# A change to a kernel

A Trainium2 kernel in raw Bass. Each change is traced through the code before it is run; then its result is given, and at the end why.

## The inputs

The reference program's inputs, by name, type and shape:

~~~text
x: float32 [64, 32, 512]
cond_128: float32 [64, 128]
fside_S_0: float32 [32]
L0_cond_W0: float32 [128, 128]
L0_cond_b0: float32 [128]
L0_cond_W1: float32 [128, 128]
L0_cond_b1: float32 [128]
L0_cond_W2: float32 [128, 8]
L0_cond_b2: float32 [8]
L0_cond_weight: float32 [8, 32, 32, 1]
L0_cond_bias_k: float32 [8, 32]
L0_attn_Wq: float32 [512, 512]
L0_attn_Wkv: float32 [512, 32]
L0_attn_Wo: float32 [512, 512]
L0_cond2_weight: float32 [32, 8, 9]
L0_cond2_c_weight: float32 [32, 128]
L0_ffn_W_org: float32 [512, 512]
L0_ffn_lora_down: float32 [8, 512, 64]
L0_ffn_lora_up: float32 [8, 64, 512]
L0_ffn_lora_keys: float32 [8, 128]
L0_ffn_Wq: float32 [128, 512]
~~~

## The kernel

This version passes the check below. Parts that the changes do not touch are left out, as marked.

~~~python
import concourse.bass as bass
from concourse import mybir
from contextlib import ExitStack
F32 = mybir.dt.float32
F32R = mybir.dt.float32r
ALU = mybir.AluOpType
ACT = mybir.ActivationFunctionType
AX = mybir.AxisListType
P = 128
BATCH, SEQ, DIM = 64, 32, 512
TOK = BATCH * SEQ
GROUPS = 8
GT = TOK // GROUPS
GB = GT // SEQ
NQ = GT // P
PH = DIM // P
HEADS, HD = 32, 16
HC = P // HD
PAIRS = GB // 2
EXPERTS, RANK = 8, 64
# ... lines 21 to 28 stand in the diff
        out[name] = (at, at + n)
        at += n
    return out, at
START_AT, START_N = columns(START)
KEEP_AT, KEEP_N = columns(KEEP)
WEIGHTS = ["wq", "wo", "wd", "worg", "wu"]
def build(nc, x_d, start_d, keep_d, kvc_d, w_d, swap_d, out_d):
    ctx = ExitStack()
    with ctx:
        def sb(name, shape, dt=F32):
            return ctx.enter_context(nc.sbuf_tensor(name, shape, dt))
        def sem(name):
            return ctx.enter_context(nc.semaphore(name))
        W = {n: sb(n, [P, 2, PH, DIM], F32R) for n in WEIGHTS}
        wkv = sb("wkv", [P, 2, PH, 4, 2 * HD], F32R)
        wconv = sb("wconv", [P, 2, 3, P], F32R)
        keep = sb("keep", [P, KEEP_N])
        c1_y = sb("c1_y", [P, 2, PH, GT], F32R)
# ... lines 47 to 53 stand in the diff
        x1 = sb("x1", [P, NQ, DIM])
# ... lines 55 to 61 stand in the diff
        mix_hl = sb("mix_hl", [P, 2, NQ, SEQ], F32R)
        smx = sb("smx", [P, PAIRS, 2 * HC])
        ssum = sb("ssum", [P, PAIRS, 2 * HC])
        srec = sb("srec", [P, PAIRS, 2 * HC])
        ysum = sb("ysum", [P, PH, GB])
        co = sb("co", [P, 4, GB * EXPERTS])
# ... lines 68 to 75 left out
        def st(name):
            a, b = START_AT[name]
            return start[:, a:b]
        def kp(name):
            a, b = KEEP_AT[name]
# ... lines 81 to 98 stand in the diff
        k_spread = sem("k_spread")
        xph_in = [sem(f"xph_in{q}") for q in range(NQ)]
        out_done = [sem(f"out_done{q}") for q in range(NQ)]
        zeroed = sem("zeroed")
# ... lines 103 to 109 stand in the diff
        x_hi, x_lo = sem("x_hi"), sem("x_lo")
        c1_mm, c1_t, c1_hi, c1_lo = sem("c1_mm"), sem("c1_t"), sem("c1_hi"), sem("c1_lo")
        kv_mm, kv_t, kv_hi, kv_lo, v_tr, v_ready = (sem("kv_mm"), sem("kv_t"), sem("kv_hi"), sem("kv_lo"),
                                                    sem("v_tr"), sem("v_ready"))
        q_mm, q_hi, q_lo = sem("q_mm"), sem("q_hi"), sem("q_lo")
        s_mm, s_bias, s_max, s_sub, s_exp, s_sum, s_rec, s_norm, s_tr, p_hi, p_lo = (
            sem("s_mm"), sem("s_bias"), sem("s_max"), sem("s_sub"), sem("s_exp"), sem("s_sum"),
            sem("s_rec"), sem("s_norm"), sem("s_tr"), sem("p_hi"), sem("p_lo"))
# ... lines 118 to 124 stand in the diff
        swap_out = [sem(f"swap_out{q}") for q in range(NQ)]
        swap_rows = [swap_d[q].rearrange("t i m j -> (i m) t j") for q in range(NQ)]
# ... lines 127 to 142 left out
        def _(sp):
            sp.dma_start(start[:, 0:START_N], start_d).then_inc(start_in, 16)
            sp.dma_start(xin[:].rearrange("p (q c) -> p q c", q=NQ), x_g[:, 0]).then_inc(x_in, 16)
            sp.dma_start(keep[:], keep_d).then_inc(keep_in, 16)
            sp.dma_start(tmp[:, 0, :], kvc_d).then_inc(kvc_in, 16)
            def load_weight(n):
                prev = [m for m in range(n) if slot_of(m) == slot_of(n)]
                if prev:
                    sp.wait_ge(w_hi, prev[-1] + 1)
# ... lines 152 to 157 stand in the diff
            def load_x1(g, q):
                sp.dma_start(x1[:, q, :], x_g[:, bass.ds(g, 1), q].squeeze(1)).then_inc(x1_in[q], 16)
            def by_phase(b):
                for q in range(NQ):
                    sp.wait_ge(x1_add, NQ * b + q + 1)
                    sp.dma_start(swap_rows[q], x1[:, q, :].rearrange("p (t j) -> p t j", t=PH)).then_inc(swap_out[q], 16)
                for q in range(NQ):
                    sp.wait_ge(swap_out[q], 16 * (b + 1))
                    sp.dma_start(xin[:, q * DIM:(q + 1) * DIM], swap_cols[q]).then_inc(xph_in[q], 16)
            def store(b, last):
                for q in range(NQ):
                    sp.wait_ge(out_add, NQ * b + q + 1)
                    sp.dma_start(out_g[:, bass.ds(b, 1), q].squeeze(1), x1[:, q, :]).then_inc(out_done[q], 16)
                for q in range(NQ):
                    sp.wait_ge(out_done[q], 16 * (b + 1))
                    if not last:
                        load_x1(b + 1, q)
# ... lines 175 to 180 stand in the diff
            sp.wait_ge(w_hi, NW)
            sp.wait_ge(w_lo, NW)
            for q in range(NQ):
# ... lines 184 to 194 stand in the diff
        @block.tensor
        def _(pe):
            def split_mm(out, a_hi, a_lo, b_hi, b_lo, first, last):
                pe.matmul(out, a_hi, b_hi, start=first, stop=False)
# ... lines 199 to 228 stand in the diff
                pe.wait_ge(mix_ready, g + 1)
                for k in range(2):
                    for t in range(2 * k, 2 * k + 2):
                        for q in range(NQ):
                            at = (t % 2) * GT + q * P
                            xs = [q_x[:, s, q * DIM + t * P:q * DIM + (t + 1) * P] for s in (HI, LO)]
                            ms = [mixd[:, s, q].rearrange("p a b -> p (a b)") for s in (HI, LO)]
                            mm = split_mm(feat[k][:, at:at + P], xs[HI], xs[LO], ms[HI], ms[LO], True, True)
                    mm.then_inc(c1_mm, 1)
            def kv_and_q(g):
                pe.wait_ge(kvc_hi, 1)
                pe.wait_ge(kvc_lo, 1)
                for t in range(PH):
# ... lines 242 to 245 left out
                    mm = split_mm(small[:, 0:GT], ws[HI], ws[LO], c1_y[:, HI, t, :], c1_y[:, LO, t, :],
# ... lines 247 to 250 left out
                for c in range(PH):
                    for t in range(PH):
                        ws = [W["wq"][:, s, t, c * P:(c + 1) * P] for s in (HI, LO)]
                        at = (c % 2) * GT
                        mm = split_mm(feat[c // 2][:, at:at + GT], ws[HI], ws[LO],
# ... lines 256 to 258 left out
            def scores(g, p):
                if p == 0:
                    pe.wait_ge(q_hi, 2 * (g + 1))
                    pe.wait_ge(q_lo, 2 * (g + 1))
                    pe.wait_ge(k_spread, 16 * HC * (g + 1))
                if p >= 2:
                    pe.wait_ge(s_bias, PAIRS * g + p - 1)
                for b in (2 * p, 2 * p + 1):
                    qs = [q_x[:, s, b * P:(b + 1) * P] for s in (HI, LO)]
                    ks = [kdiag[:, s, :, b * SEQ:(b + 1) * SEQ] for s in (HI, LO)]
                    at = (b % 2) * GT
                    mm = split_mm(sc[p % 2][:, at:at + GT], qs[HI], qs[LO], ks[HI], ks[LO], True, True)
                mm.then_inc(s_mm, 1)
            def attend(b):
                pe.wait_ge(v_ready, b + 1)
                for q in range(NQ):
                    pe.wait_ge(p_hi, PAIRS * b + 2 * q + 2)
# ... lines 276 to 300 stand in the diff
                for q in range(NQ):
                    pe.wait_ge(xph_hi, NQ * b + q + 1)
                    pe.wait_ge(xph_lo, NQ * b + q + 1)
# ... lines 304 to 316 stand in the diff
                    mm = pe.matmul(small[:, 0:GB], kp("wq2")[:, t * P:(t + 1) * P], ysum[:, t, :],
                                   start=(t == 0), stop=(t == PH - 1))
                mm.then_inc(co_mm, 1)
# ... lines 320 to 323 left out
            def lora_down(b, k):
# ... lines 325 to 328 left out
                for e in (2 * k, 2 * k + 1):
                    for t in range(PH):
                        ws = [W["wd"][:, s, t, e * P:(e + 1) * P] for s in (HI, LO)]
                        at = (e % 2) * GT
                        mm = split_mm(feat[k][:, at:at + GT], ws[HI], ws[LO],
                                      c1_y[:, HI, t, :], c1_y[:, LO, t, :], t == 0, t == PH - 1)
                mm.then_inc(h_mm, 1)
            def base(q):
                if q == 0:
                    pe.wait_ge(w_hi, 4 * PH)
# ... lines 339 to 345 stand in the diff
                pe.wait_ge(w_lo, 5 * PH)
                pe.wait_ge(h_hi, 2 * (b + 1))
                pe.wait_ge(h_lo, 2 * (b + 1))
# ... lines 349 to 355 stand in the diff
            mix(0)
# ... lines 357 to 363 left out
            with pe.Fori(1, GROUPS) as g:
# ... lines 365 to 367 left out
                kv_and_q(g)
# ... lines 369 to 380 stand in the diff
            b = GROUPS - 1
# ... lines 382 to 387 stand in the diff
            lora_down(b, 1)
# ... lines 389 to 392 left out
        def _(act):
            def copy(out, in_):
                return act.activation(out, in_, ACT.Copy)
# ... lines 396 to 398 left out
            act.activation(hmlp[:, 1, :], small[:, 0:BATCH], ACT.Gelu, bias=st("b1")).then_inc(mlp_act, 1)
            def split_weight(n):
                act.wait_ge(stage_in[slot_of(n)], 16 * stage_count(n))
                copy(W[WEIGHTS[n // PH]][:, HI, n % PH, :], stage(n)).then_inc(w_hi, 1)
            def x_split(g):
                act.wait_ge(x_in, 16 * (g + 1))
# ... lines 405 to 411 stand in the diff
                    copy(c1_y[:, HI, 2 * k:2 * k + 2, :].rearrange("p a b -> p (a b)"),
                         tmp[:, k, :]).then_inc(c1_hi, 1)
            def kvq_split(g):
                act.wait_ge(kv_t, g + 1)
# ... lines 416 to 433 stand in the diff
            def probs_split(g, p):
                act.wait_ge(s_tr, PAIRS * g + p + 1)
                copy(probsT[:, HI, 2 * p:2 * p + 2].rearrange("p a b c -> p (a b c)"),
                     soft[:, 3 + p % 2, :]).then_inc(p_hi, 1)
# ... lines 438 to 445 stand in the diff
                    copy(xphase[:, HI, 4 * q:4 * q + 4, 1:P + 1],
# ... lines 447 to 455 stand in the diff
                               scale=1.0 / (SEQ * 128.0 ** 0.5)).then_inc(co_exp, 1)
            def h_split(b):
                for k in range(2):
                    act.wait_ge(h_t, 2 * b + k + 1)
                    copy(o_h[:, HI, 2 * k:2 * k + 2, :].rearrange("p a b -> p (a b)"),
                         tmp[:, k, :]).then_inc(h_hi, 1)
# ... lines 462 to 491 left out
            with act.Fori(1, GROUPS - 1) as g:
                o_split(g - 1)
# ... lines 494 to 508 stand in the diff
            g = GROUPS - 1
            o_split(g - 1)
# ... lines 511 to 525 stand in the diff
            xph_split(g)
            y_split(g)
            coef_exp(g)
            h_split(g)
        @block.gpsimd
        def _(pool):
# ... lines 532 to 538 stand in the diff
                pool.wait_ge(w_lo, n)
                w = W[WEIGHTS[n // PH]]
                lo_of(w[:, LO, n % PH, :], stage(n), w[:, HI, n % PH, :]).then_inc(w_lo, 1)
            def x_split(g):
                pool.wait_ge(x_hi, g + 1)
                for q in range(NQ):
                    sl = slice(q * DIM, (q + 1) * DIM)
                    lo_of(q_x[:, LO, sl], xin[:, sl], q_x[:, HI, sl]).then_inc(x_lo, 1)
            def mix_product(g):
                for q in range(NQ):
                    last = pool.tensor_tensor(
# ... lines 550 to 561 left out
            def c1_split(g):
                for k in range(2):
                    pool.wait_ge(c1_hi, 2 * g + k + 1)
                    sl = [c1_y[:, s, 2 * k:2 * k + 2, :].rearrange("p a b -> p (a b)") for s in (HI, LO)]
                    lo_of(sl[LO], tmp[:, k, :], sl[HI]).then_inc(c1_lo, 1)
            def v_spread(g):
# ... lines 568 to 574 stand in the diff
                    ALU.mult).then_inc(v_ready, 1)
            def heads(ap):
                return ap.rearrange("p (h k) -> p h k", k=SEQ)
# ... lines 578 to 582 left out
            def s_normalize(g, p):
                pool.wait_ge(s_rec, PAIRS * g + p + 1)
                s = heads(soft[:, p % 3, :])
                pool.tensor_tensor(s, s, srec[:, p, :].unsqueeze(2).to_broadcast((P, 2 * HC, SEQ)),
                                   ALU.mult).then_inc(s_norm, 1)
            def xph_split(b):
                for q in range(NQ):
                    pool.wait_ge(xph_hi, NQ * b + q + 1)
# ... lines 591 to 602 stand in the diff
                    sl = [o_h[:, s, 2 * k:2 * k + 2, :].rearrange("p a b -> p (a b)") for s in (HI, LO)]
                    lo_of(sl[LO], tmp[:, k, :], sl[HI]).then_inc(h_lo, 1)
            pool.wait_ge(kvc_hi, 1)
            lo_of(wkv[:, LO], kv_in.unsqueeze(2).to_broadcast((P, PH, 4, 2 * HD)), wkv[:, HI])
            lo_of(wconv[:, LO].rearrange("p a b -> p (a b)"), tmp[:, 0, 128:512],
                  wconv[:, HI].rearrange("p a b -> p (a b)")).then_inc(kvc_lo, 1)
# ... lines 609 to 640 left out
            def body(g, last):
# ... lines 642 to 656 stand in the diff
                    mix_product(g + 1).then_inc(mix_prod, 1)
                    x_split(g + 1)
                    mix_diag(g + 1)
            with pool.Fori(1, GROUPS - 1) as g:
                body(g, False)
# ... lines 662 to 700 stand in the diff
            dve.wait_ge(mlp_mm, 3)
            dve.tensor_tensor(lg[:, 0:MIX], small[0:B, 0:MIX], st("b2")[0:B, :], add).then_inc(mixs_dve, 1)
            dve.wait_ge(mixs_dve, 1)
            dve.tensor_reduce(lg[:, 16:17], lg[:, 0:MIX], AX.X, ALU.max).then_inc(mixs_dve, 1)
# ... lines 705 to 721 left out
            def mix_reduce(g, first):
# ... lines 723 to 729 left out
                dve.tensor_copy(mix_hl[:, HI], mix_a[:]).then_inc(mix_split, 1)
# ... lines 731 to 737 stand in the diff
                    mix_att[:, q:q + 1, :].to_broadcast((P, SEQ, MIX)),
                    keep_bank[:].rearrange("p (o k) -> p o k", k=MIX), mult)
            last.then_inc(mix_prod, 1)
            dve.tensor_tensor(diag_att.rearrange("p (q k) -> p q k", k=MIX), mix_att[:],
                              st("kdiag").unsqueeze(1).to_broadcast((P, NB4, MIX)), mult).then_inc(mixs_dve, 1)
            mix_reduce(0, True)
# ... lines 744 to 751 stand in the diff
                for k in range(2):
                    if first:
# ... lines 754 to 760 stand in the diff
                dve.wait_ge(kv_mm, g + 1)
                dve.tensor_scalar(kvt, small[:, 0:GT], kp("kvscale"), None, mult).then_inc(kv_t, 1)
                dve.wait_ge(kv_hi, g + 1)
                dve.tensor_tensor(kv_hl[:, LO, :], kvt, kv_hl[:, HI, :].bitcast(F32), sub).then_inc(kv_lo, 1)
                dve.wait_ge(kv_lo, g + 1)
                dve.transpose(vnat, kv_hl.bitcast(F32).rearrange("p s n -> p (s n)")).then_inc(v_tr, 1)
# ... lines 767 to 773 stand in the diff
                dve.wait_ge(s_mm, n + 1)
                if p == 3:
                    dve.wait_ge(s_tr, n - 2)
# ... lines 777 to 783 stand in the diff
            def s_total(g, p):
                n = PAIRS * g + p
                dve.wait_ge(s_exp, n + 1)
                dve.tensor_reduce(ssum[:, p, :], heads(soft[:, p % 3, :]), AX.X, add).then_inc(s_sum, 1)
                dve.wait_ge(s_sum, n + 1)
                dve.reciprocal(srec[:, p, :], ssum[:, p, :]).then_inc(s_rec, 1)
            def s_transpose(g, p, first):
                n = PAIRS * g + p
                dve.wait_ge(s_norm, n + 1)
                if not first or p >= 2:
                    dve.wait_ge(p_lo, n - 1)
                dve.transpose(soft[:, 3 + p % 2, :], soft[:, p % 3, :]).then_inc(s_tr, 1)
            def probs_rest(g, p):
                dve.wait_ge(p_hi, PAIRS * g + p + 1)
                sl = [probsT[:, s, 2 * p:2 * p + 2].rearrange("p a b c -> p (a b c)") for s in (HI, LO)]
# ... lines 799 to 827 stand in the diff
                dve.tensor_copy(co[:, 0, 0:GB], small[:, 0:GB]).then_inc(co_dve, 1)
                dve.wait_ge(co_dve, CO * b + 1)
                dve.tensor_tensor(co[:, 1, :].rearrange("p (b e) -> p b e", e=EXPERTS),
                                  co[:, 0, 0:GB].unsqueeze(2).to_broadcast((P, GB, EXPERTS)),
                                  kp("keysT").unsqueeze(1).to_broadcast((P, GB, EXPERTS)), mult)\
# ... lines 833 to 843 left out
            def coef_3(b):
# ... lines 845 to 854 left out
                dve.tensor_scalar(coef[:, 0], pairs[:, :, :, 0], kp("even"), None, mult).then_inc(co_dve, 1)
                dve.wait_ge(co_dve, CO * b + 8)
                dve.scalar_tensor_tensor(out=coef[:, 1], in0=pairs[:, :, :, 1], scalar=kp("odd"),
                                         in1=coef[:, 0], op0=mult, op1=add).then_inc(co_dve, 1)
            def hidden(b):
# ... lines 860 to 870 stand in the diff
            def out_residual(b):
# ... lines 872 to 878 stand in the diff
            s_biased(0, 0, True)
            s_biased(0, 1, True)
            s_total(0, 0)
            s_biased(0, 2, True)
            s_total(0, 1)
# ... lines 884 to 895 left out
            def body(g, last):
# ... lines 897 to 900 left out
                q_rest(g)
# ... lines 902 to 918 stand in the diff
                s_transpose(g, 2, False)
                s_transpose(g, 3, False)
# ... lines 921 to 925 left out
            with dve.Fori(1, GROUPS - 1) as g:
                body(g, False)
            body(GROUPS - 1, True)
            b = GROUPS - 1
# ... lines 930 to 935 stand in the diff
            hidden(b)
            out_residual(b)
def kernel(**inputs):
    import numpy as np
# ... lines 940 to 944 left out
    def by_phase(rows):
        return rows.reshape(J, PH, -1)
    def cols_by_phase(m):
        return m.reshape(m.shape[0], J, PH).transpose(0, 2, 1).reshape(m.shape[0], DIM)
    def spread_rows(m, n=P):
        return np.broadcast_to(m.reshape(1, -1), (n, m.size))
    x = a["x"].reshape(BATCH // 4, 4, SEQ, DIM).transpose(0, 2, 1, 3).reshape(TOK, DIM)
    x = np.ascontiguousarray(cols_by_phase(x))
    wo = a["L0_attn_Wo"].reshape(4, 2, 4, HD, DIM).transpose(1, 0, 3, 2, 4)
# ... lines 954 to 965 left out
    wconv = np.zeros((PH, SEQ, 3, PH, SEQ), f32)
# ... lines 967 to 978 left out
    alibi = slopes.reshape(4, 1, HC, 1) * far[None, :, None, :]
    alibi = np.where((far <= 0)[None, :, None, :], alibi, f32(-1e30)).astype(f32).reshape(P, HC * SEQ)
# ... lines 981 to 986 left out
    qmask = np.zeros((P, BATCH // 4), f32)
    qmask[0:BATCH] = np.arange(BATCH)[:, None] // 4 == np.arange(BATCH // 4)[None, :]
    start = dict(
        sel=sel, qmask=qmask, condT=a["cond_128"].T, w0=a["L0_cond_W0"], w1=a["L0_cond_W1"], w2=a["L0_cond_W2"],
        b0=a["L0_cond_b0"].reshape(P, 1), b1=a["L0_cond_b1"].reshape(P, 1), b2=spread_rows(a["L0_cond_b2"]),
# ... lines 992 to 1005 stand in the diff
        "keep": np.concatenate([keep[n] for n in KEEP], axis=1),
        "kvc": kvc, **weights,
    }
    arrays = {f"in_{k}": np.ascontiguousarray(v) for k, v in arrays.items()}
# ... lines 1010 to 1018 left out
~~~

## The check

Each version is built for the chip and then run in the instruction-level simulator with its race detector on. The run must end, and the outputs must be finite and agree with the reference within bounds. A version can fail by a data race, a semaphore race, a deadlock, NaN or inf, wrong values, a read of memory that it has not written, or a refusal by the build. The simulator fills memory that was never written with NaN and refuses most reads of bytes that still belong to an earlier tile. The race detector takes semaphore waits and drains, with what follows from them, as order. Queue order serves between TensorE's matmuls and transposes, except in the row-tile case below; on another engine it does not order a compute instruction's write after an earlier compute instruction's read, whatever the distance. It also counts as data races, when nothing orders them, two engines on one PSUM bank and 32-partition quadrant, reads included; two matmuls from different row tiles of one tiling mode into one bank and quadrant; and two Pool instructions in which different Q7 cores both read or both write the same 16 partitions, the cores being counted from each operand's start partition. A wait on an engine's compute instruction covers its earlier compute instructions. Most reads of SBUF or PSUM bytes last written under another tensor's name are refused, padding included.

## Change 1, to the kernel above

~~~diff
--- before.py
+++ after.py
@@ -21,8 +21,8 @@
 MIX = 8
 HI, LO = 0, 1
 START = dict(sel=128, qmask=16, condT=64, w0=128, w1=128, w2=8, b0=1, b1=1, b2=8, bank_bias=128, bank_w=256, kdiag=8,
-             cwT=32, fside=32)
-KEEP = dict(alibi=256, kvscale=1, quad=4, lane=4, even=1, odd=1, keysT=8, wq2=512, ones=128)
+             cwT=128, fside=1)
+KEEP = dict(alibi=256, kvscale=1, quad=4, lane=4, even=1, odd=1, keysT=8, wq2=512, ones=128, ident=128)
 def columns(pack):
     at, out = 0, {}
     for name, n in pack.items():
@@ -47,7 +47,7 @@
         o_h = sb("o_h", [P, 2, PH, GT], F32R)
         q_x = sb("q_x", [P, 2, PH * GT], F32R)
         kdiag = sb("kdiag", [P, 2, HC, GT], F32R)
-        vdiag = sb("vdiag", [P, 2 * GB * P + 64], F32R)
+        vdiag = sb("vdiag", [P, 2, GB, 2, 4, HD], F32R)
         probsT = sb("probsT", [P, 2, GB, HC, SEQ], F32R)
         xphase = sb("xphase", [P, 2, GB, P + 2], F32R)
         xin = sb("xin", [P, NQ * DIM])
@@ -55,7 +55,7 @@
         tmp = sb("tmp", [P, 2, DIM])
         soft = sb("soft", [P, 5, DIM])
         aggb = sb("aggb", [P, TOK])
-        ctxb = sb("ctxb", [P, TOK])
+        ctxb = sb("ctxb", [P, BATCH])
         mixd = sb("mixd", [P, 2, NQ, 4, SEQ], F32R)
         mix_att = sb("mix_att", [P, BATCH // 4, MIX])
         mix_a = sb("mix_a", [P, NQ, SEQ])
@@ -81,18 +81,29 @@
             return keep[:, a:b]
         def q_half(s, k):
             return q_x[:, s, :].rearrange("p (b c s) -> p b c s", b=GB, c=PH)[:, :, 2 * k:2 * k + 2, :]
+        def av_part(half, q):
+            return avbank[q][0:64].rearrange("p a (b h s) -> p (a b) h s", b=2, h=HC)[:, :, 4 * half:4 * half + 4]
+        def o_part(s, half, q):
+            return o_h[64 * half:64 * half + 64, s, :, q * P:(q + 1) * P].rearrange("p h (s b) -> p b h s", b=4)
+        def yt_view(q):
+            return ytbank[q].rearrange("p (b t o) -> p b t o", b=4, t=PH)
+        def y_part(s, q):
+            return c1_y[:, s, :, q * P:(q + 1) * P].rearrange("p t (o b) -> p b t o", b=4)
         ones = kp("ones")
         kvt = tmp[:, 0, 0:GT]
         kv_hl = soft[:, 3, :].bitcast(F32R).rearrange("p (s n) -> p s n", s=2)
         vnat = tmp[:, 1, :]
         kv_in = tmp[:, 0, 0:128].rearrange("p (t n) -> p t n", t=PH)
-        bank = {n: ctx.enter_context(nc.psum_tensor(n, [P, DIM], F32))
-                for n in ["feat0", "feat1", "sc0", "sc1", "row0", "row1", "conv", "small"]}
-        feat = [bank["feat0"], bank["feat1"]]
-        sc = [bank["sc0"], bank["sc1"]]
-        row = [bank["row0"], bank["row1"]]
-        ybank = [bank["conv"], bank["feat0"]]
-        small = bank["small"]
+        def pb(name, banks=1):
+            return ctx.enter_context(nc.psum_tensor(name, [P, banks, DIM], F32))
+        feat, score, aux = pb("feat", 2), pb("score", 2), pb("aux", 2)
+        rows = [pb(f"rows{q}") for q in range(NQ)]
+        feat, sc = [feat[:, k, :] for k in range(2)], [score[:, k, :] for k in range(2)]
+        row = [r[:, 0, :] for r in rows]
+        small = aux[:, 1, :]
+        ybank = [aux[:, 0, :], feat[0]]
+        ytbank = [feat[1], aux[:, 0, :]]
+        avbank = [score, aux]
         start_in, keep_in, kvc_in = sem("start_in"), sem("keep_in"), sem("kvc_in")
         stage_in = [sem(f"stage_in{u}") for u in range(3)]
         x_in, x1_in = sem("x_in"), [sem(f"x1_in{q}") for q in range(NQ)]
@@ -103,7 +114,7 @@
         w_hi, w_lo, kvc_hi, kvc_lo = sem("w_hi"), sem("w_lo"), sem("kvc_hi"), sem("kvc_lo")
         mlp_mm, mlp_act, mixs_dve, mixs_exp, bank_kept = (sem("mlp_mm"), sem("mlp_act"), sem("mixs_dve"),
                                                           sem("mixs_exp"), sem("bank_kept"))
-        ctx_outer, ctx_mm, ctx_done = sem("ctx_outer"), sem("ctx_mm"), sem("ctx_done")
+        ctx_mm, ctx_done = sem("ctx_mm"), sem("ctx_done")
         agg_outer, agg_mm, agg_done = sem("agg_outer"), sem("agg_mm"), sem("agg_done")
         mix_prod, mix_red, mix_split, mix_ready = (sem("mix_prod"), sem("mix_red"), sem("mix_split"),
                                                    sem("mix_ready"))
@@ -118,7 +129,7 @@
         av_mm, o_hi, o_lo = sem("av_mm"), sem("o_hi"), sem("o_lo")
         wo_mm, x1_add = sem("wo_mm"), sem("x1_add")
         xph_hi, xph_lo = sem("xph_hi"), sem("xph_lo")
-        y_mm, y_t, y_sum, y_hi, y_lo = sem("y_mm"), sem("y_t"), sem("y_sum"), sem("y_hi"), sem("y_lo")
+        y_mm, y_t, yt_mm, y_sum, y_hi, y_lo = sem("y_mm"), sem("y_t"), sem("yt_mm"), sem("y_sum"), sem("y_hi"), sem("y_lo")
         co_mm, co_dve, co_exp = sem("co_mm"), sem("co_dve"), sem("co_exp")
         h_mm, h_t, h_hi, h_lo = sem("h_mm"), sem("h_t"), sem("h_hi"), sem("h_lo")
         out_mm, out_add = sem("out_mm"), sem("out_add")
@@ -152,6 +163,15 @@
                     sp.wait_ge(w_lo, prev[-1] + 1)
                 name, c = WEIGHTS[n // PH], n % PH
                 sp.dma_start(stage(n), w_d[name][:, c * DIM:(c + 1) * DIM]).then_inc(stage_in[slot_of(n)], 16)
+            def spread_k(g):
+                if type(g) is int and g == 0:
+                    sp.wait_ge(zeroed, 3)
+                sp.wait_ge(kv_hi, g + 1)
+                sp.wait_ge(kv_lo, g + 1)
+                for h in range(HC):
+                    src = 32 * (h % 4)
+                    sp.dma_start(kdiag[HD * h:HD * (h + 1), :, h, :].bitcast(F32),
+                                 kv_hl[src:src + HD, :, :].bitcast(F32)).then_inc(k_spread, 16)
             def load_x(g):
                 sp.dma_start(xin[:].rearrange("p (q c) -> p q c", q=NQ),
                              x_g[:, bass.ds(g, 1)].squeeze(1)).then_inc(x_in, 16)
@@ -175,6 +195,7 @@
             for n in range(NW):
                 load_weight(n)
                 if n == 11:
+                    spread_k(0)
                     sp.wait_ge(x_hi, 1)
                     sp.wait_ge(x_lo, NQ)
                     load_x(1)
@@ -184,11 +205,13 @@
                 load_x1(0, q)
             with sp.Fori(1, GROUPS - 1) as g:
                 by_phase(g - 1)
+                spread_k(g)
                 sp.wait_ge(xph_hi, NQ * g)
                 sp.wait_ge(xph_lo, NQ * g)
                 load_x(g + 1)
                 store(g - 1, False)
             by_phase(GROUPS - 2)
+            spread_k(GROUPS - 1)
             store(GROUPS - 2, False)
             by_phase(GROUPS - 1)
             store(GROUPS - 1, True)
@@ -199,30 +222,24 @@
                 pe.matmul(out, a_hi, b_lo, start=False, stop=False)
                 return pe.matmul(out, a_lo, b_hi, start=False, stop=last)
             pe.wait_ge(zeroed, 3)
-            def ctx_part(c):
-                pe.wait_ge(ctx_outer, c + 1)
-                pe.matmul(sc[c % 2][:], ones, soft[:, c % 2, :], start=True, stop=True).then_inc(ctx_mm, 1)
             pe.wait_ge(start_in, 16)
             pe.matmul(small[:, 0:BATCH], st("w0"), st("condT"), start=True, stop=True).then_inc(mlp_mm, 1)
-            pe.wait_ge(keep_in, 16)
-            ctx_part(0)
-            ctx_part(1)
+            pe.matmul(sc[0][:, 0:BATCH], st("cwT"), st("condT"), start=True, stop=True).then_inc(ctx_mm, 1)
             pe.wait_ge(mlp_act, 1)
             pe.matmul(small[:, 0:BATCH], st("w1"), hmlp[:, 0, :], start=True, stop=True).then_inc(mlp_mm, 1)
             pe.wait_ge(mlp_act, 2)
             pe.matmul(small[0:BATCH, 0:MIX], hmlp[:, 1, :], st("w2"), start=True, stop=True).then_inc(mlp_mm, 1)
-            for c in range(2, 4):
-                pe.wait_ge(ctx_done, c - 1)
-                ctx_part(c)
             pe.wait_ge(mixs_dve, 7)
             pe.matmul(small[:, 0:NB4 * MIX], st("sel")[0:BATCH, :], diag_att[0:BATCH, :],
                       start=True, stop=True).then_inc(mlp_mm, 1)
             def agg_part(c):
                 pe.wait_ge(agg_outer, c + 1)
-                pe.wait_ge(ctx_done, 3 + c % 2)
+                if c == 0:
+                    pe.wait_ge(keep_in, 16)
+                    pe.wait_ge(ctx_done, 1)
                 if c >= 2:
                     pe.wait_ge(agg_done, c - 1)
-                pe.matmul(sc[c % 2][:], ones, soft[:, c % 2, :], start=True, stop=True).then_inc(agg_mm, 1)
+                pe.matmul(sc[c % 2], ones, soft[:, c % 2, :], start=True, stop=True).then_inc(agg_mm, 1)
             def mix(g):
                 pe.wait_ge(x_hi, g + 1)
                 pe.wait_ge(x_lo, NQ * (g + 1))
@@ -276,25 +293,20 @@
                     pe.wait_ge(p_lo, PAIRS * b + 2 * q + 2)
                     for m in range(4):
                         n = 4 * q + m
-                        for half in range(2):
-                            vs = []
-                            for s in (HI, LO):
-                                at = (s * GB + n) * P + (64 if half == 0 else 0)
-                                vs.append(vdiag[:, at:at + P])
-                            ps = [probsT[:, s, n, 4 * half:4 * half + 4, :].rearrange("p a b -> p (a b)")
-                                  for s in (HI, LO)]
-                            mm = split_mm(sc[q][:, m * P:(m + 1) * P], vs[HI], vs[LO], ps[HI], ps[LO],
-                                          half == 0, half == 1)
+                        vs = [vdiag[:, s, n].rearrange("p z c d -> p (z c d)") for s in (HI, LO)]
+                        ps = [probsT[:, s, n].rearrange("p a b -> p (a b)") for s in (HI, LO)]
+                        mm = split_mm(avbank[q][:, m // 2, m % 2 * GT:(m % 2 + 1) * GT],
+                                      vs[HI], vs[LO], ps[HI], ps[LO], True, True)
                     mm.then_inc(av_mm, 1)
             def out_proj(b):
                 pe.wait_ge(w_hi, 2 * PH)
                 pe.wait_ge(w_lo, 2 * PH)
                 for q in range(NQ):
-                    pe.wait_ge(o_hi, NQ * b + q + 1)
-                    pe.wait_ge(o_lo, NQ * b + q + 1)
+                    pe.wait_ge(o_hi, 2 * (NQ * b + q + 1))
+                    pe.wait_ge(o_lo, 2 * (NQ * b + q + 1))
                     for c in range(PH):
                         os = [o_h[:, s, c, q * P:(q + 1) * P] for s in (HI, LO)]
-                        mm = split_mm(row[q][:], os[HI], os[LO], W["wo"][:, HI, c, :], W["wo"][:, LO, c, :],
+                        mm = split_mm(row[q], os[HI], os[LO], W["wo"][:, HI, c, :], W["wo"][:, LO, c, :],
                                       c == 0, c == PH - 1)
                     mm.then_inc(wo_mm, 1)
             def conv(b, with_front):
@@ -304,13 +316,19 @@
                     if q == 1 and with_front:
                         pe.wait_ge(q_hi, 2 * (b + 1) + 1)
                         pe.wait_ge(q_lo, 2 * (b + 1) + 1)
+                    for k in range(3):
+                        xs = [xphase[:, s, 4 * q:4 * q + 4, k:k + P] for s in (HI, LO)]
+                        mm = split_mm(ybank[q], wconv[:, HI, k, :], wconv[:, LO, k, :], xs[HI], xs[LO],
+                                      k == 0, k == 2)
+                    mm.then_inc(y_mm, 1)
+            def transpose_y(b, with_front):
+                for q in range(NQ):
+                    pe.wait_ge(y_t, NQ * b + q + 1)
+                    if q == 0 and with_front:
+                        pe.wait_ge(q_lo, 2 * (b + 1) + 2)
                     for m in range(4):
-                        n = 4 * q + m
-                        for k in range(3):
-                            xs = [xphase[:, s, n, k:k + P] for s in (HI, LO)]
-                            mm = split_mm(ybank[q][:, m * P:(m + 1) * P], xs[HI], xs[LO],
-                                          wconv[:, HI, k, :], wconv[:, LO, k, :], k == 0, k == 2)
-                    mm.then_inc(y_mm, 1)
+                        mm = pe.transpose(ytbank[q][:, m * P:(m + 1) * P], tmp[:, q, m * P:(m + 1) * P], kp("ident"))
+                    mm.then_inc(yt_mm, 1)
             def coef_query(b):
                 pe.wait_ge(y_sum, NQ * (b + 1))
                 for t in range(PH):
@@ -339,7 +357,7 @@
                     pe.wait_ge(w_lo, 4 * PH)
                 for t in range(PH):
                     ys = [c1_y[:, s, t, q * P:(q + 1) * P] for s in (HI, LO)]
-                    split_mm(row[q][:], ys[HI], ys[LO], W["worg"][:, HI, t, :], W["worg"][:, LO, t, :],
+                    split_mm(row[q], ys[HI], ys[LO], W["worg"][:, HI, t, :], W["worg"][:, LO, t, :],
                              t == 0, False)
             def lora_up(b):
                 pe.wait_ge(w_hi, 5 * PH)
@@ -349,7 +367,7 @@
                 for q in range(NQ):
                     for e in range(PH):
                         hs = [o_h[:, s, e, q * P:(q + 1) * P] for s in (HI, LO)]
-                        mm = split_mm(row[q][:], hs[HI], hs[LO], W["wu"][:, HI, e, :], W["wu"][:, LO, e, :],
+                        mm = split_mm(row[q], hs[HI], hs[LO], W["wu"][:, HI, e, :], W["wu"][:, LO, e, :],
                                       False, e == PH - 1)
                     mm.then_inc(out_mm, 1)
             agg_part(0)
@@ -369,12 +387,13 @@
                 conv(g - 1, True)
                 scores(g, 0)
                 scores(g, 1)
+                transpose_y(g - 1, True)
+                scores(g, 2)
+                scores(g, 3)
                 coef_query(g - 1)
                 lora_down(g - 1, 0)
                 coef_scores(g - 1)
-                scores(g, 2)
                 lora_down(g - 1, 1)
-                scores(g, 3)
                 base(0)
                 base(1)
                 lora_up(g - 1)
@@ -382,6 +401,7 @@
             attend(b)
             out_proj(b)
             conv(b, False)
+            transpose_y(b, False)
             coef_query(b)
             lora_down(b, 0)
             coef_scores(b)
@@ -405,7 +425,7 @@
                 copy(q_x[:, HI, :], xin[:]).then_inc(x_hi, 1)
             def aggb_copy(c):
                 act.wait_ge(agg_mm, c + 1)
-                copy(aggb[:, c * DIM:(c + 1) * DIM], sc[c % 2][:]).then_inc(agg_done, 1)
+                copy(aggb[:, c * DIM:(c + 1) * DIM], sc[c % 2]).then_inc(agg_done, 1)
             def c1_split(g):
                 for k in range(2):
                     act.wait_ge(c1_t, 2 * g + k + 1)
@@ -416,18 +436,7 @@
                 copy(kv_hl[:, HI, :], kvt).then_inc(kv_hi, 1)
                 for k in range(2):
                     act.wait_ge(q_mm, 2 * g + k + 1)
-                    if k == 1:
-                        spread_k(g)
-                    copy(q_half(HI, k), feat[k][:].rearrange("p (c b s) -> p b c s", c=2, b=GB)).then_inc(q_hi, 1)
-            def spread_k(g):
-                if type(g) is int and g == 0:
-                    act.wait_ge(zeroed, 3)
-                act.wait_ge(kv_hi, g + 1)
-                act.wait_ge(kv_lo, g + 1)
-                for h in range(HC):
-                    src = 32 * (h % 4)
-                    act.dma_start(kdiag[HD * h:HD * (h + 1), :, h, :].bitcast(F32),
-                                 kv_hl[src:src + HD, :, :].bitcast(F32)).then_inc(k_spread, 16)
+                    copy(q_half(HI, k), feat[k].rearrange("p (c b s) -> p b c s", c=2, b=GB)).then_inc(q_hi, 1)
             def exp(g, p):
                 act.wait_ge(s_sub, PAIRS * g + p + 1)
                 act.activation(soft[:, p % 3, :], soft[:, p % 3, :], ACT.Exp).then_inc(s_exp, 1)
@@ -438,8 +447,8 @@
             def o_split(b):
                 for q in range(NQ):
                     act.wait_ge(av_mm, NQ * b + q + 1)
-                    copy(o_h[:, HI, :, q * P:(q + 1) * P].rearrange("p h (s b) -> p b h s", b=4),
-                         sc[q][:].rearrange("p (b h s) -> p b h s", b=4, h=4)).then_inc(o_hi, 1)
+                    for half in range(2):
+                        copy(o_part(HI, half, q), av_part(half, q)).then_inc(o_hi, 1)
             def xph_split(b):
                 for q in range(NQ):
                     act.wait_ge(xph_in[q], 16 * (b + 1))
@@ -447,9 +456,8 @@
                          xin[:, q * DIM:(q + 1) * DIM].rearrange("p (b j) -> p b j", b=4)).then_inc(xph_hi, 1)
             def y_split(b):
                 for q in range(NQ):
-                    act.wait_ge(y_t, NQ * b + q + 1)
-                    copy(c1_y[:, HI, :, q * P:(q + 1) * P],
-                         tmp[:, q, :].rearrange("p (t n) -> p t n", t=PH)).then_inc(y_hi, 1)
+                    act.wait_ge(yt_mm, NQ * b + q + 1)
+                    copy(y_part(HI, q), yt_view(q)).then_inc(y_hi, 1)
             def coef_exp(b):
                 act.wait_ge(co_dve, CO * b + 4)
                 act.activation(co[:, 3, :], co[:, 2, :], ACT.Exp,
@@ -494,15 +502,15 @@
                 c1_split(g)
                 kvq_split(g)
                 xph_split(g - 1)
+                exp(g, 0)
                 y_split(g - 1)
-                exp(g, 0)
                 exp(g, 1)
-                coef_exp(g - 1)
                 exp(g, 2)
                 probs_split(g, 0)
+                exp(g, 3)
+                coef_exp(g - 1)
+                probs_split(g, 1)
                 h_split(g - 1)
-                exp(g, 3)
-                probs_split(g, 1)
                 probs_split(g, 2)
                 probs_split(g, 3)
                 x_split(g + 1)
@@ -511,15 +519,15 @@
             c1_split(g)
             kvq_split(g)
             xph_split(g - 1)
+            exp(g, 0)
             y_split(g - 1)
-            exp(g, 0)
             exp(g, 1)
-            coef_exp(g - 1)
             exp(g, 2)
             probs_split(g, 0)
+            exp(g, 3)
+            coef_exp(g - 1)
+            probs_split(g, 1)
             h_split(g - 1)
-            exp(g, 3)
-            probs_split(g, 1)
             probs_split(g, 2)
             probs_split(g, 3)
             o_split(g)
@@ -532,7 +540,7 @@
             def lo_of(out, whole, hi):
                 return pool.tensor_tensor(out, whole, hi.bitcast(F32), ALU.subtract)
             pool.memset(kdiag[:].bitcast(F32).rearrange("p a b c -> p (a b c)"), 0.0).then_inc(zeroed, 1)
-            pool.memset(vdiag[:].bitcast(F32), 0.0).then_inc(zeroed, 1)
+            pool.memset(vdiag[:].bitcast(F32).rearrange("p s b z c d -> p (s b z c d)"), 0.0).then_inc(zeroed, 1)
             pool.memset(xphase[:, :, :, 0:P + 2:P + 1].bitcast(F32), 0.0).then_inc(zeroed, 1)
             def split_weight(n):
                 pool.wait_ge(w_hi, n + 1)
@@ -568,7 +576,7 @@
                 pool.wait_ge(zeroed, 3)
                 pool.wait_ge(v_tr, g + 1)
                 pool.tensor_tensor(
-                    vdiag[:, 0:2 * GB * P].rearrange("p (n z c d) -> p n z c d", z=2, c=4, d=HD)[:, :, 1],
+                    vdiag[:, :, :, 0].rearrange("p s b c d -> p (s b) c d"),
                     vnat.rearrange("p (n e) -> p n e", e=2 * HD)[:, :, HD:2 * HD].unsqueeze(2)
                     .to_broadcast((P, 2 * GB, 4, HD)),
                     kp("quad").unsqueeze(1).unsqueeze(3).to_broadcast((P, 2 * GB, 4, HD)),
@@ -591,12 +599,6 @@
                     lo_of(xphase[:, LO, 4 * q:4 * q + 4, 1:P + 1],
                           xin[:, q * DIM:(q + 1) * DIM].rearrange("p (b j) -> p b j", b=4),
                           xphase[:, HI, 4 * q:4 * q + 4, 1:P + 1]).then_inc(xph_lo, 1)
-            def y_split(b):
-                for q in range(NQ):
-                    pool.wait_ge(y_hi, NQ * b + q + 1)
-                    lo_of(c1_y[:, LO, :, q * P:(q + 1) * P],
-                          tmp[:, q, :].rearrange("p (t n) -> p t n", t=PH),
-                          c1_y[:, HI, :, q * P:(q + 1) * P]).then_inc(y_lo, 1)
             def h_split(b):
                 for k in range(2):
                     pool.wait_ge(h_hi, 2 * b + k + 1)
@@ -642,15 +644,14 @@
                 c1_split(g)
                 v_spread(g)
                 xph_split(g - 1)
-                y_split(g - 1)
                 s_subtract(g, 0)
                 s_subtract(g, 1)
                 s_normalize(g, 0)
                 s_subtract(g, 2)
                 s_normalize(g, 1)
-                h_split(g - 1)
                 s_subtract(g, 3)
                 s_normalize(g, 2)
+                h_split(g - 1)
                 s_normalize(g, 3)
                 if not last:
                     pool.wait_ge(s_tr, PAIRS * g + 2)
@@ -662,39 +663,21 @@
             body(GROUPS - 1, True)
             b = GROUPS - 1
             xph_split(b)
-            y_split(b)
             h_split(b)
         @block.vector
         def _(dve):
             add, sub, mult = ALU.add, ALU.subtract, ALU.mult
             def heads(ap):
                 return ap.rearrange("p (h k) -> p h k", k=SEQ)
-            def ctx_outer_product(c):
-                if c >= 2:
-                    dve.wait_ge(ctx_mm, c - 1)
-                dve.tensor_tensor(soft[:, c % 2, :].rearrange("p (b o) -> p b o", o=SEQ),
-                                  st("condT")[:, 16 * c:16 * c + 16].unsqueeze(2).to_broadcast((P, 16, SEQ)),
-                                  st("cwT").unsqueeze(1).to_broadcast((P, 16, SEQ)), mult)\
-                   .then_inc(ctx_outer, 1)
-            def ctx_add_bias(c):
-                dve.wait_ge(ctx_mm, c + 1)
-                dve.tensor_tensor(ctxb[:, c * DIM:(c + 1) * DIM].rearrange("p (b o) -> p b o", o=SEQ),
-                                  sc[c % 2][:].rearrange("p (b o) -> p b o", o=SEQ),
-                                  st("fside").unsqueeze(1).to_broadcast((P, 16, SEQ)), add)\
-                   .then_inc(ctx_done, 1)
             def split_weight(n):
                 dve.wait_ge(w_hi, n + 1)
                 w = W[WEIGHTS[n // PH]]
                 dve.tensor_tensor(w[:, LO, n % PH, :], stage(n), w[:, HI, n % PH, :].bitcast(F32), sub)\
                    .then_inc(w_lo, 1)
             dve.wait_ge(start_in, 16)
-            ctx_outer_product(0)
-            ctx_outer_product(1)
             dve.tensor_copy(keep_bank[:], st("bank_w")).then_inc(bank_kept, 1)
-            ctx_add_bias(0)
-            ctx_add_bias(1)
-            ctx_outer_product(2)
-            ctx_outer_product(3)
+            dve.wait_ge(ctx_mm, 1)
+            dve.tensor_scalar(ctxb[:], sc[0][:, 0:BATCH], st("fside"), None, add).then_inc(ctx_done, 1)
             split_weight(0)
             split_weight(1)
             lg, B = mixs[0:BATCH], BATCH
@@ -731,7 +714,6 @@
                 dve.wait_ge(mix_split, 2 * g + 1)
                 dve.tensor_tensor(mix_hl[:, LO], mix_a[:], mix_hl[:, HI].bitcast(F32), sub).then_inc(mix_split, 1)
             dve.wait_ge(bank_kept, 1)
-            dve.wait_ge(ctx_mm, 4)
             for q in range(NQ):
                 last = dve.tensor_tensor(
                     soft[:, 1, q * 256:(q + 1) * 256].rearrange("p (o k) -> p o k", k=MIX),
@@ -744,8 +726,6 @@
             dve.wait_ge(mixs_dve, 9)
             dve.tensor_reduce(attd[:], diag_att.rearrange("p (q k) -> p q k", k=MIX), AX.X, add)\
                .then_inc(mixs_dve, 1)
-            ctx_add_bias(2)
-            ctx_add_bias(3)
             split_weight(2)
             split_weight(3)
             def c1_bias(g, first):
@@ -754,7 +734,7 @@
                         dve.wait_ge(agg_done, 1)
                     dve.wait_ge(c1_mm, 2 * g + k + 1)
                     dve.tensor_tensor(tmp[:, k, :].rearrange("p (t n) -> p t n", t=2),
-                                      feat[k][:].rearrange("p (t n) -> p t n", t=2),
+                                      feat[k].rearrange("p (t n) -> p t n", t=2),
                                       aggb[:, bass.ds(g * GT, GT)].unsqueeze(1).to_broadcast((P, 2, GT)), add)\
                        .then_inc(c1_t, 1)
             def kv(g):
@@ -767,7 +747,7 @@
             def q_rest(g):
                 for k in range(2):
                     dve.wait_ge(q_hi, 2 * g + k + 1)
-                    dve.tensor_tensor(q_half(LO, k), feat[k][:].rearrange("p (c b s) -> p b c s", c=2, b=GB),
+                    dve.tensor_tensor(q_half(LO, k), feat[k].rearrange("p (c b s) -> p b c s", c=2, b=GB),
                                       q_half(HI, k).bitcast(F32), sub).then_inc(q_lo, 1)
             def s_biased(g, p, first):
                 n = PAIRS * g + p
@@ -777,7 +757,7 @@
                 elif not first:
                     dve.wait_ge(s_tr, PAIRS * g)
                 s = soft[:, p % 3, :]
-                dve.tensor_tensor(s.rearrange("p (b n) -> p b n", b=2), sc[p % 2][:].rearrange("p (b n) -> p b n", b=2),
+                dve.tensor_tensor(s.rearrange("p (b n) -> p b n", b=2), sc[p % 2].rearrange("p (b n) -> p b n", b=2),
                                   kp("alibi").unsqueeze(1).to_broadcast((P, 2, GT)), add).then_inc(s_bias, 1)
                 dve.wait_ge(s_bias, n + 1)
                 dve.tensor_reduce(smx[:, p, :], heads(s), AX.X, ALU.max).then_inc(s_max, 1)
@@ -799,29 +779,32 @@
                 dve.tensor_tensor(sl[LO], soft[:, 3 + p % 2, :], sl[HI].bitcast(F32), sub).then_inc(p_lo, 1)
             def o_rest(b):
                 for q in range(NQ):
-                    dve.wait_ge(o_hi, NQ * b + q + 1)
-                    sl = [o_h[:, s, :, q * P:(q + 1) * P].rearrange("p h (s b) -> p b h s", b=4) for s in (HI, LO)]
-                    dve.tensor_tensor(sl[LO], sc[q][:].rearrange("p (b h s) -> p b h s", b=4, h=4),
-                                      sl[HI].bitcast(F32), sub).then_inc(o_lo, 1)
+                    for half in range(2):
+                        dve.wait_ge(o_hi, 2 * (NQ * b + q) + half + 1)
+                        dve.tensor_tensor(o_part(LO, half, q), av_part(half, q),
+                                          o_part(HI, half, q).bitcast(F32), sub).then_inc(o_lo, 1)
             def attn_residual(b):
                 for q in range(NQ):
                     dve.wait_ge(x1_in[q], 16 * (b + 1))
                     dve.wait_ge(wo_mm, NQ * b + q + 1)
-                    dve.tensor_tensor(x1[:, q, :], row[q][:], x1[:, q, :], add).then_inc(x1_add, 1)
+                    dve.tensor_tensor(x1[:, q, :], row[q], x1[:, q, :], add).then_inc(x1_add, 1)
             def y_context(b, with_front):
                 for q in range(NQ):
                     dve.wait_ge(y_mm, NQ * b + q + 1)
                     if with_front:
                         dve.wait_ge(c1_lo, 2 * (b + 2))
                         dve.wait_ge(v_ready, b + 2)
-                    yt = tmp[:, q, :].rearrange("p (t o b) -> p b t o", t=PH, b=4)
                     dve.tensor_tensor(
-                        yt, ybank[q][:].rearrange("p (b t o) -> p b t o", t=PH, b=4),
-                        ctxb[:, bass.ds(b * GT + q * P, P)].rearrange("p (b o) -> p b o", b=4).unsqueeze(2)
-                        .to_broadcast((P, 4, PH, SEQ)), add).then_inc(y_t, 1)
-                    dve.wait_ge(y_t, NQ * b + q + 1)
+                        tmp[:, q, :].rearrange("p (b j) -> p b j", b=4), ybank[q].rearrange("p (b j) -> p b j", b=4),
+                        ctxb[:, bass.ds(b * GB + 4 * q, 4)].unsqueeze(2).to_broadcast((P, 4, P)), add)\
+                       .then_inc(y_t, 1)
+            def y_rest(b):
+                for q in range(NQ):
+                    dve.wait_ge(yt_mm, NQ * b + q + 1)
+                    dve.wait_ge(y_hi, NQ * b + q + 1)
+                    dve.tensor_tensor(y_part(LO, q), yt_view(q), y_part(HI, q).bitcast(F32), sub).then_inc(y_lo, 1)
                     dve.tensor_reduce(ysum[:, :, 4 * q:4 * q + 4],
-                                      tmp[:, q, :].rearrange("p (t o b) -> p t b o", t=PH, b=4), AX.X, add)\
+                                      ytbank[q].rearrange("p (b t o) -> p t b o", b=4, t=PH), AX.X, add)\
                        .then_inc(y_sum, 1)
             def coef_1(b):
                 dve.wait_ge(co_mm, 2 * b + 1)
@@ -860,11 +843,10 @@
                 for k in range(2):
                     dve.wait_ge(h_mm, 2 * b + k + 1)
                     dve.wait_ge(co_dve, CO * (b + 1))
-                    dve.wait_ge(y_lo, NQ * b + k + 1)
-                    dve.wait_ge(y_sum, NQ * b + k + 1)
+                    dve.wait_ge(yt_mm, NQ * b + k + 1)
                     dve.tensor_tensor(
                         tmp[:, k, :].rearrange("p (e s b) -> p e s b", s=SEQ, b=4),
-                        feat[k][:].rearrange("p (e s b) -> p e s b", s=SEQ, b=4),
+                        feat[k].rearrange("p (e s b) -> p e s b", s=SEQ, b=4),
                         coef[:, 1, 2 * k:2 * k + 2, :].rearrange("p e (q b) -> p (e q) b", b=4).unsqueeze(2)
                         .to_broadcast((P, 2 * NQ, SEQ, 4)), mult)\
                        .then_inc(h_t, 1)
@@ -872,7 +854,7 @@
                 for q in range(NQ):
                     dve.wait_ge(out_mm, NQ * b + q + 1)
                     dve.wait_ge(xph_in[q], 16 * (b + 1))
-                    dve.tensor_tensor(x1[:, q, :], row[q][:], x1[:, q, :], add).then_inc(out_add, 1)
+                    dve.tensor_tensor(x1[:, q, :], row[q], x1[:, q, :], add).then_inc(out_add, 1)
             c1_bias(0, True)
             kv(0)
             q_rest(0)
@@ -902,17 +884,18 @@
                 y_context(g - 1, True)
                 s_biased(g, 0, False)
                 s_biased(g, 1, False)
+                y_rest(g - 1)
+                s_biased(g, 2, False)
+                s_total(g, 0)
                 coef_1(g - 1)
-                s_total(g, 0)
                 s_total(g, 1)
+                s_transpose(g, 0, False)
+                s_biased(g, 3, False)
                 coef_2(g - 1)
-                s_biased(g, 2, False)
-                s_transpose(g, 0, False)
+                s_transpose(g, 1, False)
+                s_total(g, 2)
                 coef_3(g - 1)
                 hidden(g - 1)
-                s_biased(g, 3, False)
-                s_transpose(g, 1, False)
-                s_total(g, 2)
                 probs_rest(g, 0)
                 probs_rest(g, 1)
                 s_total(g, 3)
@@ -930,6 +913,7 @@
             o_rest(b)
             attn_residual(b)
             y_context(b, False)
+            y_rest(b)
             coef_1(b)
             coef_2(b)
             coef_3(b)
@@ -992,14 +976,15 @@
         bank_bias=bank_bias.reshape(P, P),
         bank_w=np.repeat(kernels.transpose(2, 1, 0).reshape(SEQ, SEQ * MIX), 4, axis=0),
         kdiag=(p[:, None] // 4 == np.arange(MIX)[None, :]).astype(f32),
-        cwT=a["L0_cond2_c_weight"].T, fside=spread_rows(a["fside_S_0"]))
+        cwT=np.tile(a["L0_cond2_c_weight"].T, (1, PH)), fside=np.tile(a["fside_S_0"], PH).reshape(P, 1))
     keep = dict(
         alibi=alibi, kvscale=np.where(p % 32 < HD, HD ** -0.5, 1.0).astype(f32).reshape(P, 1),
         quad=(p[:, None] // 32 == np.arange(4)[None, :]).astype(f32),
         lane=(p[:, None] % 4 == np.arange(4)[None, :]).astype(f32),
         even=(p < RANK).astype(f32).reshape(P, 1), odd=(p >= RANK).astype(f32).reshape(P, 1),
         keysT=a["L0_ffn_lora_keys"].T,
-        wq2=by_phase(np.ascontiguousarray(a["L0_ffn_Wq"].T)).reshape(P, -1), ones=np.ones((P, P), f32))
+        wq2=by_phase(np.ascontiguousarray(a["L0_ffn_Wq"].T)).reshape(P, -1), ones=np.ones((P, P), f32),
+        ident=np.eye(P, dtype=f32))
     arrays = {
         "x": x,
         "start": np.concatenate([start[n] for n in START], axis=1),
~~~

### Trace

1. Hunks in order.
- START: `cwT=128, fside=1`; KEEP gains `ident`.
- `vdiag` becomes [P,2,8,2,4,16]; `ctxb` becomes [P,64].
- New views `av_part`, `o_part`, `yt_view`, `y_part`. PSUM: feat (2 banks), score (2), aux (2), rows (1+1). `small`=aux1, `ybank`=[aux0, feat0], `ytbank`=[feat1, aux0], `avbank`=[score, aux].
- `ctx_outer` removed, `yt_mm` added.
- `spread_k` moves from ACT to SP.
- PE: a single ctx matmul into sc0; `attend` writes `avbank`; `out_proj` waits doubled; `conv` swaps operands; new `transpose_y`; loop reordered.
- ACT: `o_split` in halves; `y_split` reads `ytbank`; reordered.
- Pool: `vdiag` memset and spread; `y_split` removed; `h_split` later.
- DVE: ctx reduced to one `tensor_scalar`; `o_rest` in halves; `y_context`; new `y_rest`; `hidden` waits `yt_mm`; reordered.
- Host: tiled `cwT`, `fside`, and `ident`.

2. Space and operands. GT=256, GB=8, NQ=2, PAIRS=4. PSUM is 2+2+2+1+1 = 8 banks, which fits. SBUF shrinks: `ctxb` loses about 8 KiB. Each `attend` output has 256 columns inside one bank. `conv` outputs have 4×128 = 512 columns. The fp32 transposes write fp32 PSUM and wait `y_t`; `ident` is covered by `keep_in` in `agg_part(0)`. `o_part` has 64 partitions and free shape b4,h4,s32. `av_part` gives (a b)=4, h 4, s 32, which matches. `o_rest` and `y_rest` each have one PSUM input.

3. `vdiag`: the memset covers everything, and the spread writes z=0. Output rows 0..63 carry values and rows 64..127 carry zeros. `av_part` reads [0:64], so the reads are of written data.

4. `attend` halves, b=0, q=0. PE writes score banks 0 and 1 (m=0,1 to bank 0; m=2,3 to bank 1), then `av_mm`=1. ACT:
`act.wait_ge(av_mm, NQ * b + q + 1)`, then
`copy(o_part(HI, half, q), av_part(half, q)).then_inc(o_hi, 1)` for half 0 (`o_hi`=1) and half 1 (`o_hi`=2).
DVE: `dve.wait_ge(o_hi, 2 * (NQ * b + q) + half + 1)`, which is ≥1 for half 0 and ≥2 for half 1.

5. Which PSUM does each half touch? `av_part(half, q)` is `avbank[q][0:64]` with only the h slice `4 * half:4 * half + 4` depending on `half`. Both halves therefore read partitions 0..63 (quadrants 0 and 1) of both banks of score, at different columns. Only the SBUF side, `o_part`, moves to partitions 64..127.

6. Is DVE's half-0 read ordered against ACT's half-1 read? DVE starts after `o_hi`≥1, which covers ACT's half 0 only. ACT's half-1 copy follows its half-0 copy with no wait between them; the loop holds no wait on `o_lo`. A chain from DVE's half-0 read back to ACT's half-1 read would need such a wait, and the whole of `o_split` is printed without one. A chain the other way would need DVE to have seen `o_hi`≥2 before `o_rest(b)`. The increments of `o_hi` are waited on only by `o_rest` and PE's `out_proj`, and `out_proj` also needs `o_lo`≥2, which comes from `o_rest` itself. An indirect route through later ACT work (`c1_split(g)`, `kvq_split(g)`) would need `o_rest(g - 1)` to sit after DVE steps such as `kv(g)`. The loop head of DVE (lines 897 to 900) is left out. The tail is printed: `o_rest(b)` for b=7 follows `body(GROUPS - 1, True)`, and ACT's `o_split(g)` follows `probs_split(g, 3)`. Every ACT instruction after `o_split(7)` is `xph_split`, `y_split`, `coef_exp` or `h_split`, and all depend on `o_rest(7)` through `out_proj`. At b=7, q=0 the DVE read after `o_hi`≥29 and the ACT read that raises `o_hi` to 30 are unordered on any arrangement of the hidden lines.

7. The Trainium skill, "PSUM — Partial Sum Buffer", states that two engines on one bank and quadrant collide even when both only read, and even at disjoint columns. The check counts this as a data race. In the old code one ACT copy per q completed before DVE's single read, so the pair did not exist. For q=1 the same pattern falls on aux banks 0 and 1. The finding is a PSUM bank conflict between ACT and DVE in `o_split`/`o_rest`, most likely met already at b=0.

8. Is anything met earlier? The prologue: the ctx matmul writes sc0 after `start_in`; DVE reads it after `ctx_mm`≥1; `agg_part(0)` waits `ctx_done`≥1 before rewriting sc0. `agg_part(1)` writes sc1 behind that. The removed `dve.wait_ge(ctx_mm, 4)` guarded PE reads of `soft` by `ctx_part`, which are gone. The prologue closes.

9. `spread_k` on SP. It waits `zeroed`, `kv_hi`, `kv_lo`. It overwrites `kdiag`, last read by `scores(g-1, ·)`; `kv_hi`≥g+1 follows `kv_mm`, a PE increment issued after those scores. `spread_k(0)` blocks SP at n=11 until kv(0), which needs `wkv` and c1, loaded earlier; wq is n=0..3. Whether the engines' `split_weight` for n≥12 precedes `kvq_split(0)` lies in left-out lines, so that deadlock question stays open. `kv_hl` is `soft[:, 3]`, overwritten by `s_transpose(g, 0)` after `s_norm`, which follows `scores(g, 0)` and its wait `k_spread`≥128(g+1), the full count.

10. `attend(b)` into aux1 (`small`): its earlier reader `coef_2(b-1)` precedes `probs_rest(b, ·)` on DVE, and `attend` waits `p_lo`. Covered. `kv_and_q(g)` writes `small` after `attend(g-1)`, while ACT and DVE read aux for q=1. `out_proj(g-1)` (waits `o_lo`≥4g) gives cover if it precedes it; lines 365 to 367 are left out.

11. `transpose_y`. q=0 writes feat1 after `q_lo`≥2(b+1)+2, the last reader of feat1. q=1 writes aux0 after `y_t`≥2b+2, which covers both `y_context` reads. `y_rest` waits `y_hi` before reading the same bank, one ACT copy per q. `lora_down` rewrites feat after `coef_query`'s `y_sum`≥2(b+1). `hidden` overwrites `tmp[:, k]` after `yt_mm`≥2b+k+1. All closed.

12. Reordered loop, g=1. PE `transpose_y(0)` needs `y_context(0)`, first on DVE. `scores(1,2)` needs `s_bias`≥5, before `y_rest`. `s_biased(1,3)` needs `s_tr`≥5 from `s_transpose(1,0)`, placed just before it. `coef_exp(0)` follows `exp(1,3)`, which needs `s_subtract(1,3)` and `s_biased(1,3)`, both ahead of `coef_2`/`coef_3`. Pool's `s_subtract(1,3)` now precedes `h_split(0)`. `coef_1(0)` needs `coef_query` after `scores(1,3)`, which needs `s_bias`≥6, already done. No cycle appears.

13. Weighing. No build refusal shows in the printed lines. The unordered ACT/DVE pair of steps 4 to 7 exists on every schedule and ranks first. The points of steps 9 and 10 rest on unseen lines and rank below it. The forecast is a data race on the score banks in `o_split`/`o_rest`.

Verdict before the run: it fails with a data race (chance of passing: 4 in 100).

### Result

The version failed with a data race.

~~~text
PsumBankConflict: PSUM bank conflict (core 0): DVE READ(score) and the earlier Activation READ(score) both use PSUM bank 2, partitions 0-31, and nothing orders them: the earlier instruction is Activation instruction #46 and engine DVE is only synchronized with Activation instructions through #45.
Prior Instruction I-1080 : ACT Activation out=[dt.float32r@o_h_set+131072:[[2048, 64], [1, 4], [256, 4], [4, 32]]] in=[dt.float32@score_set+128:[[1024, 64], [256, 4], [1, 128]], 0, 1, 0] func=ActivationFunctionType.Copy  update:S[o_hi]++1
Current Instruction I-1592 : DVE TensorTensor wait:S[o_hi]>=R[DVE_tmp_1589] out=[dt.float32r@o_h_set+1024:[[2048, 64], [1, 4], [256, 4], [4, 32]]] in=[dt.float32@score_set:[[1024, 64], [256, 4], [1, 128]], dt.float32@o_h_set:[[2048, 64], [1, 4], [256, 4], [4, 32]]] op=AluOpType.subtract  update:S[o_lo]++1
~~~

## Trying a fix

Steps 4 to 7 found it: I-1080, reading `score_set+128`, is half 1 (Activation #46), and I-1592, reading `score_set`, is half 0, synchronized only through #45. DVE must wait for both copies of each q; the same line serves `aux`, with PE's wait unchanged.

~~~diff
--- before.py
+++ after.py
@@ -781,5 +781,5 @@
                 for q in range(NQ):
                     for half in range(2):
-                        dve.wait_ge(o_hi, 2 * (NQ * b + q) + half + 1)
+                        dve.wait_ge(o_hi, 2 * (NQ * b + q + 1))
                         dve.tensor_tensor(o_part(LO, half, q), av_part(half, q),
                                           o_part(HI, half, q).bitcast(F32), sub).then_inc(o_lo, 1)
~~~

Counts 2 and 4 per round put both ACT reads of `score`, then of `aux`, before DVE's first read there. ACT reaches each count without needing `o_lo`, so no cycle arises, and its later increments are ordered behind the counted ones. `y_rest` already waits for its single copy. The remaining risk is a second fault hidden by the first, in the left-out loop heads or the reordered bodies; a pass is likely. Chance of passing: 77 in 100.

The patched version passed the check.

The pass confirms that the wait closes the reported conflict and that no second fault was hidden behind it in this check; the patched version was not run on a chip. The patch cures the fault. It gives up only the overlap of DVE's half 0 with ACT's half 1 of the same q, which was the fault itself. The wait for half 1 is now redundant, and the split evacuation stays. The try's "without needing `o_lo`" holds only within a round: from b=1 on, ACT does need the `o_lo` of earlier rounds, through `out_proj` and `y_split`. Those counts come first, so there is still no cycle.

## Why change 1 failed

The deciding rule is in the check and in the Trainium skill, "PSUM — Partial Sum Buffer": two engines that access one bank and quadrant at once collide, even with two reads at disjoint columns, and the check reports such a pair when nothing orders it.

By that page a chip would be harmed too whenever the reads overlap, with `PSUM_COLLISION` and mostly wrong read data (not run).

The trace in hindsight. Steps 4 to 6 decided it, and their counts hold (29 and 30 at b=7).

Step 12 has one false phrase: `y_context(0)` is "first on DVE". In fact `q_rest(g)` is printed ahead of it in the loop body. Step 9 says that c1 is "loaded earlier"; c1 is computed, from inputs whose loads SP issues ahead of the weights. The verdict did not depend on either phrase.

Steps 9 and 10 rested on left-out lines, step 10's `coef_2` read of `small` included. The patched version differs only in `o_rest` and passes, which settles both doubts for that version in the simulator: no deadlock from `spread_k(0)` and no race on `small`.

To carry over. When one PSUM evacuation is split into several instructions and a second engine accesses the same tile, compare the accesses by bank and 32-partition quadrant. Where two accesses of different engines share both, something must order them. Here the second engine waits for the last part that shares them, because a wait for an earlier part leaves the later ones unordered.
